# Attention RNN, routed expert FFN, two attention blocks and a feed-forward layer

A Trainium2 kernel in raw Bass, and a series of changes to it. Each change is traced through the code, then its result is given.

The kernel programs all engines by hand in one block and orders them with named semaphores; `Tally` turns each engine's own increments into waits per loop round. After a setup phase that transposes and folds weights through eight PSUM banks, a loop of `CH` = 4 chunks runs 16 RNN steps per stage while the previous chunk's 33 expert units are interleaved at fixed gaps. In each unit TensorE fills gate and up banks, ScalarE takes the tanh, VectorE multiplies, GPSIMD applies the routing coefficient (`k_half` in the last unit), and TensorE accumulates the down projection in `bank(5)`, which VectorE adds to `xT` at the end of the stage. A loop over 16 batch pairs then runs two attention blocks, and a loop over 4 chunks runs the feed-forward layer and stores the output. Scratch buffers such as `ga`, `gu`, `hid` and `x1c` are reused from unit to unit or round to round, so each reuse needs a wait on the earlier reader.

## The inputs

The reference program's inputs, by name, type and shape:

~~~text
x: float32 [32, 64, 128]
cond_1024: float32 [32, 128]
ctx_1024: float32 [32, 64, 128]
L0_xcond_W_attn: float32 [64, 256]
L0_xcond_b_attn: float32 [64]
L0_xcond_W_comb: float32 [128, 256]
L0_xcond_b_comb: float32 [128]
L0_xcond_W_ih: float32 [128, 128]
L0_xcond_b_ih: float32 [128]
L0_xcond_W_hh: float32 [128, 128]
L0_xcond_b_hh: float32 [128]
L0_xcond_W_out: float32 [128, 128]
L0_xcond_b_out: float32 [128]
L0_ffn_router_w: float32 [64, 128]
L0_ffn_e_bias: float32 [64]
L0_ffn_Wg: float32 [64, 128, 64]
L0_ffn_Wu: float32 [64, 128, 64]
L0_ffn_Wd: float32 [64, 64, 128]
L0_ffn_SWg: float32 [128, 128]
L0_ffn_SWu: float32 [128, 128]
L0_ffn_SWd: float32 [128, 128]
L1_xcond_attn1_wq: float32 [128, 1024]
L1_xcond_attn1_wk: float32 [128, 1024]
L1_xcond_attn1_wv: float32 [128, 1024]
L1_xcond_attn1_wo: float32 [1024, 128]
L1_xcond_attn1_bo: float32 [128]
L1_xcond_attn2_wq: float32 [128, 1024]
L1_xcond_attn2_wk: float32 [128, 1024]
L1_xcond_attn2_wv: float32 [128, 1024]
L1_xcond_attn2_wo: float32 [1024, 128]
L1_xcond_attn2_bo: float32 [128]
L1_xcond_ff_w1: float32 [128, 1024]
L1_xcond_ff_b1: float32 [1024]
L1_xcond_ff_w2: float32 [512, 128]
L1_xcond_ff_b2: float32 [128]
L1_xcond_norm1_w: float32 [128, 256]
L1_xcond_norm1_b: float32 [256]
L1_xcond_norm2_w: float32 [128, 256]
L1_xcond_norm2_b: float32 [256]
L1_xcond_norm3_w: float32 [128, 256]
L1_xcond_norm3_b: float32 [256]
L1_ffn_weight: float32 [128, 128]
L1_ffn_disha: float32 [64, 128]
~~~

## The kernel

This version passes the check below. Parts that the changes do not touch are left out, as marked.

~~~python
from contextlib import ExitStack
import concourse.bass as bass
from concourse import mybir
F32 = mybir.dt.float32
F16 = mybir.dt.float16
ALU = mybir.AluOpType
ACT = mybir.ActivationFunctionType
AX_X = mybir.AxisListType.X
P = 128
EPS = 1e-5
SPLIT = 4097.0
TAKEN = -3.0e38
IDLE_GAPS = 4
class Tally:
    def __init__(self, engine, sem, per):
        self.engine, self.sem, self.per = engine, sem, per
        self.base, self.n = 0, 0
    def round(self, k):
        assert self.n in (0, self.per), (self.n, self.per)
        self.base, self.n = k * self.per, 0
    def end(self):
        assert self.n == self.per, (self.n, self.per)
    def mark(self, ins):
        ins.then_inc(self.sem, 1)
        self.n += 1
    def settle(self, ins):
        self.mark(ins)
        self.engine.wait_ge(self.sem, self.base + self.n)
def build(nc, ins, out):
    B, T, D = ins["x"].shape
    L = ins["ctx_1024"].shape[1]
    E, _, I = ins["L0_ffn_Wg"].shape
    TL = P // B
    NT = T // TL
    CH = 4
    TPC = NT // CH
    SPC = T // CH
    CT = SPC * B
    PAIRS = E // 2
    NPAIR = B // 2
    G = 8
    GE = E // G
    TOPG = 4
    DH = 64
    H = ins["L1_xcond_attn1_wq"].shape[1] // DH
    HP = H // 2
    FC = ins["L1_xcond_ff_w2"].shape[0] // P
    assert D == P and L == 64 and I == 64 and CT == 512 and H == 16 and TPC == 4
    ctx = ExitStack()
    with ctx:
        def sb(name, shape, dt=F32):
            return ctx.enter_context(nc.sbuf_tensor(name, shape, dt))
        def sem(name):
            return ctx.enter_context(nc.semaphore(name))
# ... lines 55 to 89 left out
        M = [sb(f"M{a}", [P, H, P]) for a in range(2)]
# ... lines 91 to 170 left out
        PT = wu_f[:, 2048:3072].rearrange("p (b r d) -> p b r d", b=2, d=P)
        OT = wu_f[:, 3072:4096].rearrange("p (h b q) -> p h b q", b=2, q=64)
        ps = ctx.enter_context(nc.psum_tensor("ps", [P, 8, 512], F32))
        s = {n: sem(n) for n in (
            "consts_ready", "waited_apart", "pick_ready", "x_in", "rnn_w_in", "ctx_in", "moe_w_in", "att_w_in", "qk_in", "norm_in", "out_stored",
            "setup_ps", "setup_dve", "setup_act", "dve_setup", "den0_ready", "den_ready", "xn_ready", "pool_chain", "exact_ready",
            "xnc_ready", "logits_ready", "nmax_ready", "exp_ready", "diag_ready", "eT_ready", "eb_ready",
            "comb_ps_ready", "comb_ready", "hn_ready", "h_ready", "rnn_dve",
            "wout_ps", "flags_ready", "cnt_ready", "stats_ready", "rstd_ready", "norm_ready", "tr_ready",
            "x1T_ready", "xn2T_ready", "router_ps", "ez_ready", "coef_ready", "coefT_ps", "coefT_ready",
            "pro_dve", "gu_ps", "cb_ps", "th_ready", "cb_ready", "gu_ready", "hid_ready", "y_ready", "x2_ready",
            "unit_dve",
            "a_slices", "a_x2T", "a_xin", "a_stats", "a_rstd", "a_norm", "a_nT", "a_hT", "a_Gps", "a_Gdve", "a_Gact",
            "a_Vps", "a_V", "a_Sps", "a_sub", "a_exp", "a_rsum", "a_P", "a_PTps", "a_PT", "a_Ops", "a_O",
            "a_Wps", "a_dve", "a_pool", "vbd_zero",
            "f_stats", "f_rstd", "f_norm", "f_nT", "f_hT", "f_up", "f_gelu", "f_hid", "f_down", "f_nT2", "f_n2", "f_last", "f_dve", "f_pool", "f_out")}
        def apart(eng):
            eng.sem_inc(s["waited_apart"], 1)
        def bank(i):
            return ps[:, i, :]
        groups = []
        def tr(in_):
            return ("t", in_)
# ... lines 194 to 210 left out
        N_RNN = len(groups)
# ... lines 212 to 216 left out
        for a in range(2):
            for g in range(4):
                heads = range(8 * (g // 2) + g % 2, 8 * (g // 2) + 8, 2)
                groups.append(("none", [((h % 8 // 2) * P, ("m", big[64 * (h % 2):64 * (h % 2) + 64, 2 * a, h // 2, :],
                                                       big[64 * (h % 2):64 * (h % 2) + 64, 2 * a + 1, h // 2, :]))
                                        for h in heads],
                               M[a][:, heads[0]:heads[-1] + 1:2, :], N_RNN + 8 - 1))
        n_norm = len(groups)
        groups.append(("norm_in", [(j * B, ("m", norm_w[:, j // 2, (j % 2) * P:(j % 2 + 1) * P], condT))
                                   for j in range(6)], ss[:, :, :].rearrange("p a b -> p (a b)"), 2))
        N_SETUP = len(groups)
        def evacuated(eng, g):
            eng.wait_ge(s["setup_act"] if g % 2 else s["setup_dve"], g // 2 + 1)
        def width(items):
            last, what = items[-1]
            n = what[1].shape[0] if what[0] == "t" else what[2].shape[-1]
            return last + n
        def evac(eng, copy, g, post=None):
            need, items, dst, _ = groups[g]
            eng.wait_ge(s["setup_ps"], g + 1)
            src = bank(g % 8)[:, 0:width(items)]
            if len(dst.shape) == 3:
                src = src.rearrange("p (a b) -> p a b", b=P)
            copy(dst, src).then_inc(s["setup_act"] if g % 2 else s["setup_dve"], 1)
        GAPS = IDLE_GAPS * SPC
        PRO = {0: 0, 1: 1, 3: 2, 5: 3, 7: 4, 9: 5, 12: 6}
        UNITS = PAIRS + 1
        U0, U1 = 13, 60
        unit_gap = [U0 + (n * (U1 - U0)) // (UNITS - 1) for n in range(UNITS)]
        units_at = {g: [n for n in range(UNITS) if unit_gap[n] == g] for g in range(GAPS + 4)}
        block = ctx.enter_context(nc.Block())
        @block.sync
        def _(sp):
            xv = ins["x"].rearrange("b (n t) d -> t b n d", t=TL)
            for tl in range(TL):
                sp.dma_start(xtok[tl * B:(tl + 1) * B, :, :], xv[tl]).then_inc(s["x_in"], 16)
            for a in range(2):
                sp.dma_start(ctx_tok[a * L:(a + 1) * L, :, :],
                             ins["ctx_1024"].rearrange("(j a) l d -> a l j d", a=2)[a]).then_inc(s["ctx_in"], 16)
            for a in range(2):
                for j, w in enumerate(("wq", "wk")):
                    sp.dma_start(raw_qk[:, 2 * a + j, :], ins[f"L1_xcond_attn{a + 1}_{w}"]).then_inc(s["qk_in"], 16)
            sp.dma_start(wg[:, :, :], ins["L0_ffn_Wg"].rearrange("e h i -> h e i")).then_inc(s["moe_w_in"], 16)
            for sbuf, name in ((swg, "L0_ffn_SWg"), (swu, "L0_ffn_SWu"), (swd, "L0_ffn_SWd")):
                sp.dma_start(sbuf[:, :], ins[name]).then_inc(s["moe_w_in"], 16)
            evacuated(sp, N_SETUP - 1)
            evacuated(sp, N_SETUP - 2)
            sp.dma_start(wu[:, :, :], ins["L0_ffn_Wu"].rearrange("e h i -> h e i")).then_inc(s["moe_w_in"], 16)
            for a in range(2):
                sp.dma_start(wd[a * I:(a + 1) * I, :, :],
                             ins["L0_ffn_Wd"].rearrange("(n a) i h -> a i n h", a=2)[a]).then_inc(s["moe_w_in"], 16)
            for a in range(2):
                sp.dma_start(wv[a][:, :], ins[f"L1_xcond_attn{a + 1}_wv"]).then_inc(s["att_w_in"], 16)
                for half in range(2):
                    view = ins[f"L1_xcond_attn{a + 1}_wo"].rearrange("(r A s d) n -> A s d r n", A=2, s=2, d=DH)
                    for t in range(2):
                        sp.dma_start(wo[a][half * DH:(half + 1) * DH, t::2, :], view[half, t])\
                          .then_inc(s["att_w_in"], 16)
                sp.dma_start(bo_row[a][:, :], ins[f"L1_xcond_attn{a + 1}_bo"].unsqueeze(0)).then_inc(s["att_w_in"], 16)
            sp.dma_start(w1[:, :], ins["L1_xcond_ff_w1"]).then_inc(s["att_w_in"], 16)
            sp.dma_start(w2[:, :, :], ins["L1_xcond_ff_w2"].rearrange("(c p) n -> p c n", p=P)).then_inc(s["att_w_in"], 16)
            sp.dma_start(b1c[:, :], ins["L1_xcond_ff_b1"].rearrange("(c p) -> p c", p=P),
                         allow_slow_non_contiguous=True).then_inc(s["att_w_in"], 16)
            sp.dma_start(b2_row[:, :], ins["L1_xcond_ff_b2"].unsqueeze(0)).then_inc(s["att_w_in"], 16)
            outv = out.rearrange("b t d -> (b t) d").rearrange("(n p) d -> p n d", p=P)
            with sp.Fori(0, CH) as j:
                sp.wait_ge(s["f_out"], j + 1)
                sp.dma_start(outv[:, bass.ts(j, TPC), :], x2tok[:, bass.ts(j, TPC), :]).then_inc(s["out_stored"], 16)
            sp.wait_ge(s["out_stored"], 16 * CH)
        ATT_DMAS = 2 * (1 + 4 + 1) + 4
        RNN_DMAS = 16
        MOE_DMAS = 7
        NORM_DMAS = 6
        @block.gpsimd
        def _(pool):
            chain = [0]
            def settle(ins_):
                chain[0] += 1
                ins_.then_inc(s["pool_chain"], 1)
                pool.wait_ge(s["pool_chain"], chain[0])
            for m in (ident, ident16):
                settle(nc.gpsimd.memset(m[:, :], 0.0))
# ... lines 299 to 322 left out
            nc.gpsimd.memset(ones_row[:, :], 1.0).then_inc(s["consts_ready"], 2)
            pool.wait_ge(s["den0_ready"], 1)
            half_b = k_half.broadcast_to([P, NT])
            nc.gpsimd.tensor_tensor(den, var, half_b, ALU.pow).then_inc(s["den0_ready"], 1)
            def pool_chunk(k, c):
                c0 = c * TPC
                def tok(t):
                    return t[:, bass.ds(c0, TPC), :]
                def col(v):
                    return v[:, bass.ds(c0, TPC)].unsqueeze(2).broadcast_to([P, TPC, P])
                qh, ql, p, w, t, u, e = (ex[:, i, :].rearrange("p (n d) -> p n d", d=P) for i in range(7))
                q = tok(xn)
                split_b = k_split.unsqueeze(2).broadcast_to([P, TPC, P])
                add, sub, mul = ALU.add, ALU.subtract, ALU.mult
                for o, a, b, op in ((t, q, split_b, mul), (u, t, q, sub), (qh, t, u, sub), (ql, q, qh, sub),
                                    (p, q, col(den), mul), (t, qh, col(den_hi), mul), (t, t, p, sub),
                                    (w, qh, col(den_lo), mul), (t, t, w, add), (w, ql, col(den_hi), mul),
                                    (t, t, w, add), (w, ql, col(den_lo), mul), (t, t, w, add),
                                    (e, tok(cen), p, sub), (e, e, t, sub), (e, e, col(rden), mul)):
                    k.settle(nc.gpsimd.tensor_tensor(o, a, b, op))
                    apart(pool)
                k.mark(nc.gpsimd.tensor_tensor(tok(cen), q, e, add))
            pool.wait_ge(s["xn_ready"], 1)
            ex_t = Tally(pool, s["exact_ready"], 17)
            with pool.Fori(0, CH) as c:
                ex_t.round(c)
                pool_chunk(ex_t, c)
                ex_t.end()
            pool.wait_ge(s["exact_ready"], CH * 17)
            pool.wait_ge(s["setup_ps"], N_RNN)
            settle(nc.gpsimd.memset(pick, 0.0))
            for half in range(2):
                view = pick[half * E:(half + 1) * E].rearrange("p n (a i) -> p n a i", a=2)
                nc.gpsimd.affine_select(out=view, in_=view, compare_op=ALU.not_equal, fill=1.0, base=0,
                                        pattern=[[-2, PAIRS], [-1, 2], [0, I]], channel_multiplier=1)\
                  .then_inc(s["pick_ready"], 1)
            pool.wait_ge(s["pick_ready"], 2)
            def stage(m):
                t = Tally(pool, s["rstd_ready"], 2)
                t.round(m)
                pool.wait_ge(s["stats_ready"], m + 1)
                t.settle(nc.gpsimd.tensor_tensor(rstd[:, :], mv[:, :, 1], k_eps.broadcast_to([P, TPC]), ALU.add))
                t.mark(nc.gpsimd.tensor_tensor(rstd[:, :], rstd[:, :], k_rsqrt.broadcast_to([P, TPC]), ALU.pow))
                for n in range(UNITS):
                    done = m * UNITS + n
                    pool.wait_ge(s["gu_ready"], done + 1)
                    if n < PAIRS:
                        pool.wait_ge(s["cb_ready"], m * PAIRS + n + 1)
                    if n >= 2:
                        pool.wait_ge(s["y_ready"], done - 1)
                    other = cbs[:, n % 2, :] if n < PAIRS else k_half.broadcast_to([P, CT])
                    nc.gpsimd.tensor_tensor(hid[:, n % 2, :], gu[:, n % 2, :], other, ALU.mult)\
                      .then_inc(s["hid_ready"], 1)
            stage(0)
            with pool.Fori(1, CH) as m:
                stage(m)
            pool.wait_ge(s["y_ready"], CH * UNITS)
            nc.gpsimd.memset(Vbd[:, :, :, :], 0.0).then_inc(s["vbd_zero"], 1)
            with pool.Fori(0, NPAIR) as i:
                t = Tally(pool, s["a_pool"], 3)
                t.round(i)
                for n in range(3):
                    pool.wait_ge(s["a_stats"], i * 3 + n + 1)
                    t.settle(nc.gpsimd.tensor_tensor(arstd[:, :], amv[:, 1:2], k_eps, ALU.add))
                    nc.gpsimd.tensor_tensor(arstd[:, :], arstd[:, :], k_rsqrt, ALU.pow).then_inc(s["a_rstd"], 1)
                    if n > 0:
                        for b in range(2):
                            pool.wait_ge(s["a_rsum"], i * 4 + (n - 1) * 2 + b + 1)
                            nc.gpsimd.tensor_tensor(Pn[:, b, :, :], Pm[:, b, :, :],
                                                    asum[:, b, :].unsqueeze(2).broadcast_to([P, HP, 64]), ALU.mult)\
                              .then_inc(s["a_P"], 1)
            with pool.Fori(0, CH) as j:
                t = Tally(pool, s["f_pool"], 2)
                t.round(j)
                for n in range(2):
                    pool.wait_ge(s["f_stats"], j * 2 + n + 1)
                    t.settle(nc.gpsimd.tensor_tensor(rstd[:, :], mv[:, :, 1], k_eps.broadcast_to([P, TPC]), ALU.add))
                    nc.gpsimd.tensor_tensor(rstd[:, :], rstd[:, :], k_rsqrt.broadcast_to([P, TPC]), ALU.pow)\
                      .then_inc(s["f_rstd"], 1)
        @block.scalar
        def _(act):
# ... lines 404 to 423 left out
            def setup(g):
                evac(act, copy, g)
            for g in range(1, N_SETUP, 2):
                setup(g)
            def rnn_exp(t):
                act.wait_ge(s["nmax_ready"], t + 1)
                nc.scalar.activation(e_sb[:, :], bank(6)[0:B, 0:2 * L], ACT.Exp, bias=nmax[:, :],
                                     accum_out=esum[:, :]).then_inc(s["exp_ready"], 1)
            def rnn_tanh(t, st):
                act.wait_ge(s["hn_ready"], t + 1)
                nc.scalar.activation(Hc[:, st, :], bank(7)[:, 64:64 + B], ACT.Tanh, bias=bh[:, :])\
                  .then_inc(s["h_ready"], 1)
            def xn_chunk(k):
                if not isinstance(k, int):
                    act.wait_ge(s["hn_ready"], k * SPC)
                nc.scalar.copy(xnc[:, :], xnT[:, bass.ds(k * CT, CT)]).then_inc(s["xnc_ready"], 1)
            def part(m, p):
                if p == 3:
                    act.wait_ge(s["tr_ready"], 2 * m + 1)
                    nc.scalar.copy(xT[:, :, bass.ds(m * SPC, SPC)].rearrange("p b t -> p t b"),
                                   bank(1).rearrange("p (t b) -> p t b", b=B)).then_inc(s["x1T_ready"], 1)
                elif p == 4:
                    act.wait_ge(s["router_ps"], m + 1)
                    nc.scalar.activation(ez[:, :, :], bank(0)[:, 0:TPC * E].rearrange("p (n e) -> p n e", e=E),
                                         ACT.Exp, scale=-1.0).then_inc(s["ez_ready"], 1)
                elif p == 6:
                    act.wait_ge(s["coefT_ps"], m + 1)
                    nc.scalar.copy(coefT[:, :], bank(4)[:, 0:256].bitcast(F16)).then_inc(s["coefT_ready"], 1)
            def unit(m, n):
                done = m * UNITS + n
                act.wait_ge(s["gu_ps"], done + 1)
                if n >= 2:
                    act.wait_ge(s["gu_ready"], done - 1)
                nc.scalar.activation(th[:, n % 2, :], bank(n % 2), ACT.Tanh, scale=0.5).then_inc(s["th_ready"], 1)
                if n < PAIRS:
                    act.wait_ge(s["cb_ps"], m * PAIRS + n + 1)
                    if n >= 2:
                        act.wait_ge(s["hid_ready"], done - 1)
                    nc.scalar.copy(cbs[:, n % 2, :], bank(4)).then_inc(s["cb_ready"], 1)
            def stage(k, rnn, moe):
                if rnn:
                    xn_chunk(k)
                for gap in range(GAPS):
                    st, place = divmod(gap, IDLE_GAPS)
                    if rnn:
                        if place == 0:
                            rnn_exp(k * SPC + st)
                        elif place == 3:
                            rnn_tanh(k * SPC + st, st)
                    if moe:
                        if gap in PRO:
                            part(k - 1, PRO[gap])
                        for n in units_at[gap]:
                            unit(k - 1, n)
            evacuated(act, 2)
            nc.scalar.copy(Hc[:, SPC - 1, :], condT).then_inc(s["h_ready"], 1)
            evacuated(act, N_RNN - 1)
            evacuated(act, N_RNN - 2)
            stage(0, True, False)
            with act.Fori(1, CH) as k:
                stage(k, True, True)
            stage(CH, False, True)
            with act.Fori(0, NPAIR) as i:
                act.wait_ge(s["x2_ready"], CH)
                nc.scalar.copy(x2s[:, :], xT[:, :, :].rearrange("p b t -> p (b t)")[:, bass.ts(i, P)]).then_inc(s["a_slices"], 1)
                nc.scalar.copy(ctxs[:, :], ctxT[:, bass.ts(i, P)]).then_inc(s["a_slices"], 1)
                act.wait_ge(s["vbd_zero"], 1)
                for a in range(2):
# ... lines 492 to 507 left out
                    for b in range(2):
                        act.wait_ge(s["a_PTps"], q * 2 + b + 1)
                        nc.scalar.copy(PT[:, b, :, :], bank(4 + b).rearrange("p (r x) -> p r x", x=P)).then_inc(s["a_PT"], 1)
            with act.Fori(0, CH) as j:
                for c in range(FC):
                    act.wait_ge(s["f_up"], j * 2 * FC + 2 * c + 2)
# ... lines 514 to 518 left out
        def _(dve):
            V = nc.vector
            chain = [0]
            def settle(ins_):
                chain[0] += 1
                ins_.then_inc(s["dve_setup"], 1)
                dve.wait_ge(s["dve_setup"], chain[0])
# ... lines 526 to 541 left out
            sc = ex[:, 0:4, :].rearrange("p a b -> p (a b)")
            for c in range(CH):
                settle(V.tensor_tensor_scan(sc[:, c * CT:(c + 1) * CT], blockmask[:, :], xn_flat[:, c * CT:(c + 1) * CT],
                                            0.0, mul, add))
# ... lines 546 to 553 left out
            def split(hi, lo, a, t, u):
                settle(V.tensor_scalar(t, a, SPLIT, None, mul))
                settle(V.tensor_tensor(u, t, a, sub))
                settle(V.tensor_tensor(hi, t, u, sub))
                settle(V.tensor_tensor(lo, a, hi, sub))
# ... lines 559 to 577 left out
            def setup(g):
                evac(dve, V.tensor_copy, g)
            for g in range(0, N_SETUP, 2):
                setup(g)
            settle(V.tensor_tensor(bh[:, :], b2col[:, 0:1], b2col[:, 1:2], add))
            dve.wait_ge(s["norm_in"], 16 * 8)
            evacuated(dve, 2)
            settle(V.tensor_tensor(w_eff[:, :], w_T2[:, P:2 * P], dd[:, :], add))
            rt = Tally(dve, s["rnn_dve"], SPC)
            pt = Tally(dve, s["pro_dve"], 84)
            ut = Tally(dve, s["unit_dve"], UNITS)
            def rnn(t, place):
                if place == 0:
                    dve.wait_ge(s["logits_ready"], t + 1)
                    V.tensor_reduce(nmax[:, :], bank(6)[0:B, 0:L], AX_X, ALU.max, negate=True)\
                     .then_inc(s["nmax_ready"], 1)
                elif place == 1:
                    dve.wait_ge(s["exp_ready"], t + 1)
                    rt.settle(V.reciprocal(rsum[:, :], esum[:, :]))
                    V.tensor_scalar(diag[:, :], ident[0:B, 0:B], rsum[:, :], 2.0, mul, mul)\
                     .then_inc(s["diag_ready"], 1)
                    dve.wait_ge(s["eT_ready"], t + 1)
                    V.tensor_tensor(eb[:, :], bank(7)[:, 0:B], ebmask[:, :], mul).then_inc(s["eb_ready"], 1)
                elif place == 2:
                    dve.wait_ge(s["comb_ps_ready"], t + 1)
                    V.tensor_scalar(comb[:, :], bank(6)[:, 128:128 + B], bcomb[:, :], 0.0, add, ALU.max)\
                     .then_inc(s["comb_ready"], 1)
            def part(m, p):
# ... lines 606 to 618 left out
                elif p == 2:
                    dve.wait_ge(s["cnt_ready"], m + 1)
                    pt.settle(V.tensor_scalar(keep[:, :], bank(2)[:, 0:TPC], 0.0, None, ALU.is_equal))
                    dve.wait_ge(s["wout_ps"], m + 1)
                    dve.wait_ge(s["exact_ready"], CH * 17)
                    for t in range(TPC):
                        pt.mark(V.scalar_tensor_tensor(x1c[:, t, :], bank(0)[:, t * P:(t + 1) * P], keep[:, t:t + 1],
# ... lines 626 to 673 left out
                        pt.mark(V.max(top8[:, t, :], masked[:, t, :]))
                    dve.wait_ge(s["pro_dve"], pt.base + pt.n)
                    apart(dve)
                    for t in range(TPC):
                        pt.mark(V.match_replace(left[:, t, :], top8[:, t, :], masked[:, t, :], TAKEN))
                    dve.wait_ge(s["pro_dve"], pt.base + pt.n)
                    pt.settle(V.scalar_tensor_tensor(coef[:, :, :].rearrange("p n e -> p (n e)"),
                                                     left[:, :, :].rearrange("p n e -> p (n e)"), TAKEN / 2,
                                                     score[:, :, :].rearrange("p n e -> p (n e)"), ALU.is_lt, mul))
                    pt.settle(V.tensor_reduce(csum[:, :], coef[:, :, :], AX_X, add))
                    pt.settle(V.tensor_scalar(csum[:, :], csum[:, :], 1e-20, None, add))
                    pt.settle(V.reciprocal(csum[:, :], csum[:, :]))
                    pt.settle(V.tensor_scalar(csum[:, :], csum[:, :], 2.5 * 0.5, None, mul))
                    pt.settle(V.tensor_tensor(coef[:, :, :], coef[:, :, :],
                                              csum[:, :].unsqueeze(2).broadcast_to([P, TPC, E]), mul))
                    pt.settle(V.tensor_copy(coef2[:, :, 0, :], coef[:, :, :]))
                    V.tensor_tensor(coef2[:, :, 1, :], coef[:, :, :], coef2[:, :, 0, :], sub).then_inc(s["coef_ready"], 1)
            def unit(m, n):
                done = m * UNITS + n
                dve.wait_ge(s["th_ready"], done + 1)
                if not (isinstance(done, int) and done == 0):
                    dve.wait_ge(s["gu_ready"], done)
                ut.settle(V.scalar_tensor_tensor(ga[:, :], th[:, n % 2, :], 1.0, bank(n % 2), add, mul))
                if n >= 2:
                    dve.wait_ge(s["hid_ready"], done - 1)
                V.tensor_tensor(gu[:, n % 2, :], ga[:, :], bank(2 + n % 2), mul).then_inc(s["gu_ready"], 1)
            def stage(k, rnn_on, moe):
                if rnn_on:
                    rt.round(k)
                if moe:
                    pt.round(k - 1)
                    ut.round(k - 1)
                for gap in range(GAPS + 1):
                    st, place = divmod(gap, IDLE_GAPS)
                    if rnn_on and gap < GAPS:
                        rnn(k * SPC + st, place)
                    if moe:
                        if gap in PRO:
                            part(k - 1, PRO[gap])
                        for n in units_at.get(gap - 1, []):
                            unit(k - 1, n)
                if moe:
                    m = k - 1
                    dve.wait_ge(s["y_ready"], (m + 1) * UNITS)
                    dst = xT[:, :, bass.ds(m * SPC, SPC)].rearrange("p b t -> p t b")
                    dve.wait_ge(s["x1T_ready"], m + 1)
                    V.tensor_tensor(dst, dst, bank(5).rearrange("p (t b) -> p t b", b=B), add)\
                     .then_inc(s["x2_ready"], 1)
            stage(0, True, False)
            with dve.Fori(1, CH) as k:
                stage(k, True, True)
            stage(CH, False, True)
            evacuated(dve, n_norm)
            for j in range(6):
                last = V.tensor_scalar(ss[:, j, :], ss[:, j, :], norm_b[:, j:j + 1], 1.0 if j % 2 == 0 else 0.0, add, add)
                settle(last)
            at = Tally(dve, s["a_dve"], 15)
            with dve.Fori(0, NPAIR) as i:
                at.round(i)
                dve.wait_ge(s["a_x2T"], i + 1)
                x2ps = bank(0)[:, 0:P]
                x2 = x2tok[:, bass.ds(i, 1), :].rearrange("p n d -> p (n d)")
                at.settle(V.tensor_copy(x2, x2ps))
                def stats_of(x, n):
                    at.settle(V.bn_stats(ast[:, :], x))
                    apart(dve)
                    V.bn_aggr(amv[:, :], ast[:, :]).then_inc(s["a_stats"], 1)
                    dve.wait_ge(s["a_rstd"], i * 3 + n + 1)
                stats_of(x2ps, 0)
                at.settle(V.tensor_scalar(xin[:, :], x2ps, amv[:, 0:1], arstd[:, :], sub, mul))
                a2 = a2tok[:, bass.ds(i, 1), :].rearrange("p n d -> p (n d)")
                for a, (res, new) in enumerate(((xin[:, :], r1[:, :]), (r1[:, :], a2))):
                    q = i * 2 + a
                    stats_of(res, a + 1)
                    V.tensor_scalar(nrm[:, :], res, amv[:, 0:1], arstd[:, :], sub, mul).then_inc(s["a_norm"], 1)
                    dve.wait_ge(s["a_nT"], q + 1)
                    for b in range(2):
# ... lines 751 to 757 left out
                    for b in range(2):
                        dve.wait_ge(s["a_Sps"], q * 2 + b + 1)
                        S = bank(2 + b).rearrange("p (h k) -> p h k", k=64)
                        at.settle(V.tensor_reduce(amax[:, b, :], S, AX_X, ALU.max))
                        V.tensor_tensor(Pm[:, b, :, :], S, amax[:, b, :].unsqueeze(2).broadcast_to([P, HP, 64]), sub)\
                         .then_inc(s["a_sub"], 1)
                    for b in range(2):
                        dve.wait_ge(s["a_exp"], q * 2 + b + 1)
                        at.settle(V.tensor_reduce(asum[:, b, :], Pm[:, b, :, :], AX_X, add))
                        V.reciprocal(asum[:, b, :], asum[:, b, :]).then_inc(s["a_rsum"], 1)
                    for b in range(2):
                        dve.wait_ge(s["a_Ops"], q * 2 + b + 1)
                        V.tensor_copy(OT[:, :, b, :], bank(6 + b).rearrange("p (h x) -> p h x", x=64)).then_inc(s["a_O"], 1)
                    dve.wait_ge(s["a_Wps"], q + 1)
                    last = V.tensor_tensor(new, bank(1)[:, 128:256], res, add)
                    if a == 0:
                        at.settle(last)
                    else:
                        at.mark(last)
                dve.wait_ge(s["a_dve"], at.base + at.n)
                at.end()
            ft = Tally(dve, s["f_dve"], 18)
            with dve.Fori(0, CH) as j:
                ft.round(j)
                a2 = a2tok[:, bass.ts(j, TPC), :]
                x2 = x2tok[:, bass.ts(j, TPC), :]
                def norm4(n, src):
                    for t in range(TPC):
                        ft.mark(V.bn_stats(stats[:, t, :], src[:, t, :]))
                    dve.wait_ge(s["f_dve"], ft.base + ft.n)
                    apart(dve)
                    for t in range(TPC):
                        last = V.bn_aggr(mv[:, t, :], stats[:, t, :])
                        if t < TPC - 1:
                            ft.mark(last)
                    last.then_inc(s["f_stats"], 1)
                    dve.wait_ge(s["f_rstd"], j * 2 + n + 1)
                    for t in range(TPC):
                        V.tensor_scalar(xn2c[:, t, :], src[:, t, :], mv[:, t, 0:1], rstd[:, t:t + 1], sub, mul)\
                         .then_inc(s["f_norm"], 1)
                ft.settle(V.tensor_copy(x1c[:, :, :], a2))
                norm4(0, x1c)
                dve.wait_ge(s["f_nT"], j + 1)
                v8 = bank(0).rearrange("p (b t) -> p b t", t=T)
                h8 = xn2T[:, :].rearrange("p (b t) -> p b t", t=T)
                ft.settle(V.tensor_tensor(h8, v8, ss[:, 4, bass.ds(j * 8, 8)].unsqueeze(2).broadcast_to([P, 8, T]), mul))
                V.tensor_tensor(h8, h8, ss[:, 5, bass.ds(j * 8, 8)].unsqueeze(2).broadcast_to([P, 8, T]), add)\
                 .then_inc(s["f_hT"], 1)
                for c in range(FC):
                    dve.wait_ge(s["f_gelu"], j * FC + c + 1)
                    V.scalar_tensor_tensor(hid4[:, c, :], bank(c), b1c[:, c:c + 1], th4[:, c, :], add, mul)\
                     .then_inc(s["f_hid"], 1)
                dve.wait_ge(s["f_down"], j + 1)
                x1f = x1c[:, :, :].rearrange("p n d -> p (n d)")
                ft.settle(V.tensor_tensor(x1f, bank(4), x1f, add))
                ft.settle(V.tensor_tensor(x1c[:, :, :], x1c[:, :, :], x2, add))
                norm4(1, x1c)
                dve.wait_ge(s["f_last"], j + 1)
                V.tensor_tensor(x2, x1c[:, :, :], bank(6).rearrange("p (n d) -> p n d", d=P), add)\
                 .then_inc(s["f_out"], 1)
                dve.wait_ge(s["f_out"], j + 1)
                ft.end()
        @block.tensor
        def _(pe):
            mm = nc.tensor.matmul
            need = {"rnn_w_in": 16 * 15, "ctx_in": 32, "xn_ready": 1, "qk_in": 64,
                    "norm_in": 16 * 8}
            def setup(g):
                what, items, dst, after = groups[g]
                if what != "none":
                    pe.wait_ge(s[what], need[what])
                if after is not None:
                    evacuated(pe, after)
                    evacuated(pe, after - 1)
                if g >= 8:
                    evacuated(pe, g - 8)
                for n, (col, item) in enumerate(items):
                    if item[0] == "t":
                        in_ = item[1]
                        k = in_.shape[0]
                        last = nc.tensor.transpose(bank(g % 8)[:, col:col + k], in_, ident[0:k, 0:k])
                    else:
                        last = mm(bank(g % 8)[:, col:col + item[2].shape[-1]], item[1], item[2], start=True, stop=True)
                last.then_inc(s["setup_ps"], 1)
            pe.wait_ge(s["consts_ready"], 2)
            for g in range(N_SETUP):
                setup(g)
            evacuated(pe, N_SETUP - 1)
            evacuated(pe, N_SETUP - 2)
            def rnn(t, st, place):
                h_prev = Hc[:, (st - 1) % SPC, :]
                xs = xnc[:, st * B:(st + 1) * B]
                logits, comb_ps = bank(6)[0:B, 0:2 * L], bank(6)[:, 128:128 + B]
                eT, hn = bank(7)[:, 0:B], bank(7)[:, 64:64 + B]
                if place == 0:
                    if st == 0:
                        pe.wait_ge(s["xnc_ready"], (t + 1) if isinstance(t, int) else kk[0] + 1)
                    mm(logits, xs, w_attnT[:, 0, :], start=True, stop=False)
                    mm(logits, ones_row[0:1, 0:B], battn_row[:, :], start=False, stop=False)
                    pe.wait_ge(s["h_ready"], t + 1)
                    mm(logits, h_prev, w_attnT[:, 1, :], start=False, stop=True).then_inc(s["logits_ready"], 1)
                elif place == 1:
                    pe.wait_ge(s["diag_ready"], t + 1)
                    mm(eT, e_sb[:, :], diag[:, :], start=True, stop=True).then_inc(s["eT_ready"], 1)
                elif place == 2:
                    mm(comb_ps, w_T[:, 0, :], xs, start=True, stop=False)
                    pe.wait_ge(s["eb_ready"], t + 1)
                    for j in range(NPAIR):
                        last = mm(comb_ps[:, 2 * j:2 * j + 2], encC[:, j, :], eb[:, 2 * j:2 * j + 2],
                                  start=False, stop=(j == NPAIR - 1))
                    last.then_inc(s["comb_ps_ready"], 1)
                else:
                    mm(hn, w_T[:, 3, :], h_prev, start=True, stop=False)
                    pe.wait_ge(s["comb_ready"], t + 1)
                    mm(hn, w_T[:, 2, :], comb[:, :], start=False, stop=True).then_inc(s["hn_ready"], 1)
# ... lines 873 to 903 left out
            def unit(m, n):
                done = m * UNITS + n
                if n == 0:
                    pe.wait_ge(s["ez_ready"], m + 1)
                    pe.wait_ge(s["x1T_ready"], m + 1)
                    pe.wait_ge(s["moe_w_in"], 16 * MOE_DMAS)
                if n >= 2:
                    pe.wait_ge(s["gu_ready"], done - 1)
                a, b = (wg[:, 2 * n:2 * n + 2, :].rearrange("p e i -> p (e i)"),
                        wu[:, 2 * n:2 * n + 2, :].rearrange("p e i -> p (e i)")) if n < PAIRS else (swg[:, :], swu[:, :])
                mm(bank(n % 2), a, xn2T[:, :], start=True, stop=True)
                mm(bank(2 + n % 2), b, xn2T[:, :], start=True, stop=True).then_inc(s["gu_ps"], 1)
                if n < PAIRS:
                    if n == 0:
                        pe.wait_ge(s["coefT_ready"], m + 1)
                        pe.wait_ge(s["pick_ready"], 2)
                    else:
                        pe.wait_ge(s["cb_ready"], m * PAIRS + n)
                    mm(bank(4), pick[:, n, :], coefT[:, :],
                       start=True, stop=True).then_inc(s["cb_ps"], 1)
            def down(m, n):
                pe.wait_ge(s["hid_ready"], m * UNITS + n + 1)
                if n == 0 and not (isinstance(m, int) and m == 0):
                    pe.wait_ge(s["x2_ready"], m)
                mm(bank(5), wd[:, n, :] if n < PAIRS else swd[:, :], hid[:, n % 2, :],
                   start=(n == 0), stop=(n == UNITS - 1)).then_inc(s["y_ready"], 1)
            def stage(k, rnn_on, moe):
                kk[0] = k
                for gap in range(GAPS + 2):
                    st, place = divmod(gap, IDLE_GAPS)
                    if rnn_on and gap < GAPS:
                        rnn(k * SPC + st, st, place)
                    if moe:
                        if gap in PRO:
                            part(k - 1, PRO[gap])
                        for n in units_at.get(gap - 2, []):
                            down(k - 1, n)
                        for n in units_at[gap]:
                            unit(k - 1, n)
            stage(0, True, False)
            with pe.Fori(1, CH) as k:
                stage(k, True, True)
            stage(CH, False, True)
            pe.wait_ge(s["x2_ready"], CH)
            pe.wait_ge(s["att_w_in"], 16 * ATT_DMAS)
            with pe.Fori(0, NPAIR) as i:
                pe.wait_ge(s["a_slices"], i * 2 + 2)
                nc.tensor.transpose(bank(0)[:, 0:P], x2s[:, :], ident[:, :]).then_inc(s["a_x2T"], 1)
                for a in range(2):
                    q = i * 2 + a
                    src = hT if a == 0 else ctxs
                    pe.wait_ge(s["a_norm"], q + 1)
                    nc.tensor.transpose(bank(1)[:, 0:P], nrm[:, :], ident[:, :]).then_inc(s["a_nT"], 1)
                    pe.wait_ge(s["a_hT"], q * 2 + 2)
                    for g in range(4):
                        for h in range(4):
                            last = mm(bank(2 + g)[:, h * P:(h + 1) * P], M[a][:, 4 * g + h, :], hT[:, :],
                                      start=True, stop=True)
                        last.then_inc(s["a_Gps"], 1)
                    for v in range(2):
                        last = mm(bank(6 + v), src[:, :], wv[a][:, v * 512:(v + 1) * 512], start=True, stop=True)
                    last.then_inc(s["a_Vps"], 1)
                    pe.wait_ge(s["a_Gdve"], q * 2 + 2)
                    pe.wait_ge(s["a_Gact"], q * 2 + 2)
# ... lines 968 to 995 left out
                    last.then_inc(s["a_Wps"], 1)
            with pe.Fori(0, CH) as j:
                pe.wait_ge(s["f_norm"], j * 2 * TPC + TPC)
                for t in range(TPC):
# ... lines 1000 to 1021 left out
_OUT = (32, 64, 128)
def kernel(**inputs):
# ... lines 1024 to 1028 left out
    for name, value in inputs.items():
        a = np.ascontiguousarray(value)
        arrays[f"in_{name}"] = a
        aps[name] = nc.dram_tensor(f"in_{name}", a.shape, mybir.dt.from_np(a.dtype), kind="ExternalInput").ap()
    out = nc.dram_tensor("out_x", _OUT, F32, kind="ExternalOutput").ap()
# ... lines 1034 to 1037 left out
~~~

## The check

Each version is built for the chip and then run in the instruction-level simulator with its race detector on. The run must end, and the outputs must be finite and agree with the reference within bounds. A version can fail by a data race (a PSUM bank conflict among them), a semaphore race, a deadlock, NaN or inf, wrong values, a read of memory that it has not written, or a refusal by the build. The simulator fills memory that was never written with NaN and refuses most reads of bytes that still belong to an earlier tile.

## Change 1, to the kernel above

~~~diff
--- before.py
+++ after.py
@@ -691,7 +691,7 @@
             def unit(m, n):
                 done = m * UNITS + n
                 dve.wait_ge(s["th_ready"], done + 1)
-                if not (isinstance(done, int) and done == 0):
+                if n > 0:
                     dve.wait_ge(s["gu_ready"], done)
                 ut.settle(V.scalar_tensor_tensor(ga[:, :], th[:, n % 2, :], 1.0, bank(n % 2), add, mul))
                 if n >= 2:
@@ -714,6 +714,7 @@
                             unit(k - 1, n)
                 if moe:
                     m = k - 1
+                    dve.wait_ge(s["gu_ready"], (m + 1) * UNITS)
                     dve.wait_ge(s["y_ready"], (m + 1) * UNITS)
                     dst = xT[:, :, bass.ds(m * SPC, SPC)].rearrange("p b t -> p t b")
                     dve.wait_ge(s["x1T_ready"], m + 1)
@@ -923,8 +924,6 @@
                        start=True, stop=True).then_inc(s["cb_ps"], 1)
             def down(m, n):
                 pe.wait_ge(s["hid_ready"], m * UNITS + n + 1)
-                if n == 0 and not (isinstance(m, int) and m == 0):
-                    pe.wait_ge(s["x2_ready"], m)
                 mm(bank(5), wd[:, n, :] if n < PAIRS else swd[:, :], hid[:, n % 2, :],
                    start=(n == 0), stop=(n == UNITS - 1)).then_inc(s["y_ready"], 1)
             def stage(k, rnn_on, moe):
@@ -944,7 +943,6 @@
             with pe.Fori(1, CH) as k:
                 stage(k, True, True)
             stage(CH, False, True)
-            pe.wait_ge(s["x2_ready"], CH)
             pe.wait_ge(s["att_w_in"], 16 * ATT_DMAS)
             with pe.Fori(0, NPAIR) as i:
                 pe.wait_ge(s["a_slices"], i * 2 + 2)
~~~

The change limits the vector `unit` wait on `gu_ready` to `n > 0`, adds a `gu_ready` wait before the stage-end add, and deletes both tensor-engine waits on `x2_ready`. Two things are to be checked: whether the add's read of `bank(5)` is ordered before the next stage's first `down` writes it, and whether a stage's last read of `ga` is complete before the next stage's first `unit` overwrites it.

For m = 1, `down(m, 0)` waits for `hid_ready` at 34, since `UNITS` is 33. GPSIMD's 34th product issues after `pool.wait_ge(s["gu_ready"], done + 1)`, and the 34th `gu_ready` increment sits on VectorE's multiply in `unit(1, 0)`, queued behind the add that reads `bank(5)`. The Trainium skill's PSUM page gives VectorE a strict FIFO queue and fires updates on completion, so the read is over before the `start=True` matmul. Ahead of attention, ScalarE's `act.wait_ge(s["x2_ready"], CH)` precedes both `a_slices` increments that TensorE awaits before its first write.

`ga` is read by the multiply that carries `gu_ready`. Units 0 to 32 are all queued by gap 61 of a VectorE stage, so the new wait asks for 33, 66, 99 and 132, counts made by earlier instructions. The next `unit(m, 0)` follows that wait on VectorE, and units 1 to 32 keep their wait at `done`. The first stage has no earlier unit, so every overwrite of `ga` comes after the completed read.

Verdict: it passes the check.

Result: the version passed the check.

## Change 2, to the kernel above

~~~diff
--- before.py
+++ after.py
@@ -18,8 +18,6 @@
     def round(self, k):
         assert self.n in (0, self.per), (self.n, self.per)
         self.base, self.n = k * self.per, 0
-    def end(self):
-        assert self.n == self.per, (self.n, self.per)
     def mark(self, ins):
         ins.then_inc(self.sem, 1)
         self.n += 1
@@ -347,16 +345,13 @@
             with pool.Fori(0, CH) as c:
                 ex_t.round(c)
                 pool_chunk(ex_t, c)
-                ex_t.end()
             pool.wait_ge(s["exact_ready"], CH * 17)
-            pool.wait_ge(s["setup_ps"], N_RNN)
             settle(nc.gpsimd.memset(pick, 0.0))
             for half in range(2):
                 view = pick[half * E:(half + 1) * E].rearrange("p n (a i) -> p n a i", a=2)
                 nc.gpsimd.affine_select(out=view, in_=view, compare_op=ALU.not_equal, fill=1.0, base=0,
                                         pattern=[[-2, PAIRS], [-1, 2], [0, I]], channel_multiplier=1)\
                   .then_inc(s["pick_ready"], 1)
-            pool.wait_ge(s["pick_ready"], 2)
             def stage(m):
                 t = Tally(pool, s["rstd_ready"], 2)
                 t.round(m)
@@ -691,8 +686,6 @@
             def unit(m, n):
                 done = m * UNITS + n
                 dve.wait_ge(s["th_ready"], done + 1)
-                if not (isinstance(done, int) and done == 0):
-                    dve.wait_ge(s["gu_ready"], done)
                 ut.settle(V.scalar_tensor_tensor(ga[:, :], th[:, n % 2, :], 1.0, bank(n % 2), add, mul))
                 if n >= 2:
                     dve.wait_ge(s["hid_ready"], done - 1)
@@ -727,7 +720,7 @@
             for j in range(6):
                 last = V.tensor_scalar(ss[:, j, :], ss[:, j, :], norm_b[:, j:j + 1], 1.0 if j % 2 == 0 else 0.0, add, add)
                 settle(last)
-            at = Tally(dve, s["a_dve"], 15)
+            at = Tally(dve, s["a_dve"], 4 + 2 * (2 + 2 + 1))
             with dve.Fori(0, NPAIR) as i:
                 at.round(i)
                 dve.wait_ge(s["a_x2T"], i + 1)
@@ -775,8 +768,7 @@
                     else:
                         at.mark(last)
                 dve.wait_ge(s["a_dve"], at.base + at.n)
-                at.end()
-            ft = Tally(dve, s["f_dve"], 18)
+            ft = Tally(dve, s["f_dve"], 2 * (4 + 3) + 1 + 1 + 1)
             with dve.Fori(0, CH) as j:
                 ft.round(j)
                 a2 = a2tok[:, bass.ts(j, TPC), :]
@@ -815,8 +807,6 @@
                 dve.wait_ge(s["f_last"], j + 1)
                 V.tensor_tensor(x2, x1c[:, :, :], bank(6).rearrange("p (n d) -> p n d", d=P), add)\
                  .then_inc(s["f_out"], 1)
-                dve.wait_ge(s["f_out"], j + 1)
-                ft.end()
         @block.tensor
         def _(pe):
             mm = nc.tensor.matmul
@@ -842,8 +832,8 @@
             pe.wait_ge(s["consts_ready"], 2)
             for g in range(N_SETUP):
                 setup(g)
-            evacuated(pe, N_SETUP - 1)
-            evacuated(pe, N_SETUP - 2)
+            evacuated(pe, N_RNN - 1)
+            evacuated(pe, N_RNN - 2)
             def rnn(t, st, place):
                 h_prev = Hc[:, (st - 1) % SPC, :]
                 xs = xnc[:, st * B:(st + 1) * B]
~~~

The change removes `Tally.end` and several waits, lowers the tensor engine's post-setup waits to `N_RNN`, and rewrites the `a_dve` and `f_dve` counts as sums. Two things are to be checked: whether each rewritten `Tally` count equals the marks its loop body makes per round, and whether every setup read of memory shared with `pick` is ordered before the `memset` of `pick`.

The printed lines of a pair round mark `at` three times before the loop over `a` and six times for each `a`, 15 in all; the new sum is 14. A feed-forward round marks `ft` 1 + 7 + 1 + 1 + 1 + 7 = 18 times; the new sum is 17. Both counts run short from the second round. The `memset` of `pick` keeps no wait on a TensorE count, but it stands behind 4 × 17 GPSIMD operations.

The break comes sooner. The eight `M[a]` groups follow `N_RNN` with consecutive indices, so `bank(g % 8)` puts one on bank 6, where g is even and VectorE copies it out. The `norm_in` group waits only for the first of those copies, whose bank it reuses; the new waits stop at `N_RNN - 1`. The last copy out of bank 6 is covered by no TensorE wait before `rnn`. `rnn` at t = 0 then writes `logits` into `bank(6)` once `xnc_ready` is 1, which ScalarE sets after `evacuated` waits that stop at `N_RNN - 1`. Write and read share a bank unordered, in stage 0, before any attention or feed-forward round.

Verdict: it fails with a data race.

Result: the version failed with a data race.

~~~text
PsumBankConflict: PSUM bank conflict (core 0): PE WRITE(ps) and the earlier DVE READ(ps) both use PSUM bank 6, partitions 0-31, and nothing orders them: the earlier instruction is DVE instruction #63 and engine PE is only synchronized with DVE instructions through #59. Two engines may not access one 2048-byte PSUM bank within the same 32-partition quadrant at the same time, reads included and whether or not their bytes overlap (here partitions 0-127 on DVE and 0-31 on PE): the bank is one single-ported RAM per partition and the hardware does not arbitrate. On trn2 the NEFF runs to completion and NRT reports TRAINIUM_NC_ERROR_TYPE_PSUM_COLLISION (NRT_EXEC_COMPLETED_WITH_ERR, code 1004), a colliding read can return corrupted data and a colliding Activation or DVE write is mostly dropped; measured for every pairing of a PE write, an Activation read or write and a DVE read or write in one block, clean across quadrants and across banks. Order the two with a semaphore wait, or put them on different banks. (neuron-cc's scheduler fences such pairs, in a pass concourse does not run; Tile serializes the accesses to each PSUM bank.)
[cut]
~~~

## Change 3, to the kernel above

~~~diff
--- before.py
+++ after.py
@@ -923,8 +923,6 @@
                        start=True, stop=True).then_inc(s["cb_ps"], 1)
             def down(m, n):
                 pe.wait_ge(s["hid_ready"], m * UNITS + n + 1)
-                if n == 0 and not (isinstance(m, int) and m == 0):
-                    pe.wait_ge(s["x2_ready"], m)
                 mm(bank(5), wd[:, n, :] if n < PAIRS else swd[:, :], hid[:, n % 2, :],
                    start=(n == 0), stop=(n == UNITS - 1)).then_inc(s["y_ready"], 1)
             def stage(k, rnn_on, moe):
@@ -944,7 +942,6 @@
             with pe.Fori(1, CH) as k:
                 stage(k, True, True)
             stage(CH, False, True)
-            pe.wait_ge(s["x2_ready"], CH)
             pe.wait_ge(s["att_w_in"], 16 * ATT_DMAS)
             with pe.Fori(0, NPAIR) as i:
                 pe.wait_ge(s["a_slices"], i * 2 + 2)
~~~

The change deletes the tensor engine's two waits on `x2_ready`, one before a stage's first `down` matmul and one before the attention loop. Two things are to be checked: whether `hid_ready` orders the vector add's read of `bank(5)` before the next stage's `start=True` matmul into it, and whether `a_slices` orders the attention loop's first tensor-engine writes after the last stage's `x2_ready` add.

With `UNITS` = 33 and m = 1, `pe.wait_ge(s["hid_ready"], m * UNITS + n + 1)` asks for 34 at n = 0. GPSIMD's 34th product issues after `pool.wait_ge(s["gu_ready"], done + 1)`, which is 34 too. That increment belongs to VectorE's multiply in `unit(1, 0)`, issued at gap 14 of the stage that follows the add reading `bank(5)`. The Trainium skill's PSUM page states that VectorE's queue is strict FIFO and that an engine's updates fire on completion, so count 34 means the add has read the bank. The matmul with `start=True` comes after it.

Each stage-end add raises `x2_ready` once, four times for m = 0 to 3. ScalarE's pair loop opens with `act.wait_ge(s["x2_ready"], CH)` and then makes the copies `x2s` and `ctxs`, each adding 1 to `a_slices`. TensorE's loop opens with `pe.wait_ge(s["a_slices"], i * 2 + 2)`, 2 in the first trip. The transpose into `bank(0)` and the later matmuls into `bank(2 + g)`, bank 5 included, stand behind that wait, so they follow the last add.

Verdict: it passes the check.

Result: the version passed the check.

## Change 4, to the kernel above

~~~diff
--- before.py
+++ after.py
@@ -691,7 +691,7 @@
             def unit(m, n):
                 done = m * UNITS + n
                 dve.wait_ge(s["th_ready"], done + 1)
-                if not (isinstance(done, int) and done == 0):
+                if n > 0:
                     dve.wait_ge(s["gu_ready"], done)
                 ut.settle(V.scalar_tensor_tensor(ga[:, :], th[:, n % 2, :], 1.0, bank(n % 2), add, mul))
                 if n >= 2:
@@ -940,11 +940,12 @@
                             down(k - 1, n)
                         for n in units_at[gap]:
                             unit(k - 1, n)
+                if moe:
+                    pe.wait_ge(s["x2_ready"], k)
             stage(0, True, False)
             with pe.Fori(1, CH) as k:
                 stage(k, True, True)
             stage(CH, False, True)
-            pe.wait_ge(s["x2_ready"], CH)
             pe.wait_ge(s["att_w_in"], 16 * ATT_DMAS)
             with pe.Fori(0, NPAIR) as i:
                 pe.wait_ge(s["a_slices"], i * 2 + 2)
~~~

The change limits the vector `unit` wait on `gu_ready` to `n > 0` and replaces the tensor engine's final `x2_ready` wait with one at the end of every `moe` stage. Two things are to be checked: whether the previous stage's last read of `ga` is complete before `unit` with `n == 0` overwrites it, and whether `x2_ready` can reach `k` without later tensor-engine work.

The last reader of `ga` in a stage is the multiply of unit 32, which raises `gu_ready` to 33(m + 1). GPSIMD's product for that unit waits for this very count, `pool.wait_ge(s["gu_ready"], done + 1)`. TensorE's `down(m, 32)` waits for that product in `hid_ready`, and its matmul raises `y_ready` to 33(m + 1). VectorE ends the stage with `dve.wait_ge(s["y_ready"], (m + 1) * UNITS)`, so it passes only with the multiply complete. The next `unit(m, 0)` follows on VectorE, and its overwrite of `ga` is ordered.

In the stage of `k`, m is `k - 1`, and its add is the k-th to raise `x2_ready`. The add needs `y_ready` at 33k and `x1T_ready` at k. TensorE queues its last `down` at gap 62 of 0 to 65 and its last RNN step at gap 63, both ahead of the new wait, and `unit(k - 1, 0)` has already awaited `x1T_ready` at k. The count arrives without later TensorE work, and at `k` = `CH` the wait is for 4, as before attention.

Verdict: it passes the check.

Result: the version passed the check.

## Change 5, on top of change 3

~~~diff
--- before.py
+++ after.py
@@ -714,6 +714,7 @@
                             unit(k - 1, n)
                 if moe:
                     m = k - 1
+                    dve.wait_ge(s["gu_ready"], (m + 1) * UNITS)
                     dve.wait_ge(s["y_ready"], (m + 1) * UNITS)
                     dst = xT[:, :, bass.ds(m * SPC, SPC)].rearrange("p b t -> p t b")
                     dve.wait_ge(s["x1T_ready"], m + 1)
@@ -815,7 +816,6 @@
                 dve.wait_ge(s["f_last"], j + 1)
                 V.tensor_tensor(x2, x1c[:, :, :], bank(6).rearrange("p (n d) -> p n d", d=P), add)\
                  .then_inc(s["f_out"], 1)
-                dve.wait_ge(s["f_out"], j + 1)
                 ft.end()
         @block.tensor
         def _(pe):
~~~

The change adds a vector wait on `gu_ready` before the stage-end add into `xT` and removes the vector wait on `f_out` that closes each feed-forward round. Two things are to be checked: whether the final add's read of `x1c` is complete before the next round's copy overwrites `x1c`, and whether that add's read of `bank(6)` is ordered before the tensor engine next writes `bank(6)`.

A feed-forward round ends with `V.tensor_tensor(x2, x1c[:, :, :], bank(6).rearrange("p (n d) -> p n d", d=P), add)`, which reads all 512 columns of `x1c` and raises `f_out` on completion. VectorE's next instruction is the following round's `ft.settle(V.tensor_copy(x1c[:, :, :], a2))`, which writes those columns. `ft.end()` and `ft.round(j)` add no wait, and `settle` waits behind the copy, not before it. With the `f_out` wait gone, nothing makes the copy await the add's completion, at each of three hand-overs between 4 rounds: a write unordered after a read. The Trainium skill's VectorE page calls the flush after each op a start-to-start gap and not a data-visibility fence; the race detector finds no awaited completion.

TensorE's next round opens with `pe.wait_ge(s["f_norm"], j * 2 * TPC + TPC)`, 12 at j = 1. Round 0 supplies 8, and counts 9 to 12 come from `norm4(0, x1c)`, behind the add in VectorE's strict FIFO queue. `bank(6)` is safe, so the break is at `x1c`.

Verdict: it fails with a data race.

Result: the version failed with a data race.

~~~text
RaceCondition: Single-core race (core 0)
WRITE(ex) without proper synchronization with prior op READ(ex) which is DVE instruction #1701, but this WRITE is only synchronized with DVE instructions through #1700.
Prior Instruction I-3403 : DVE TensorTensor wait:S[f_last]>=R[DVE_tmp_3334] out=[dt.float32@xn_set:R[DVE_tmp_3378][[2048, 128], [1, 512]]] in=[dt.float32@ex_set:[[3584, 128], [1, 512]], dt.float32@ps_set+3072:[[4096, 128], [1, 512]]] op=AluOpType.add  update:S[f_out]++1
Current Instruction I-3299 : DVE TensorCopy out=[dt.float32@ex_set:[[3584, 128], [1, 512]]] in=[dt.float32@cen_set:R[DVE_tmp_3306][[2048, 128], [1, 512]]]  update:S[f_dve]++1
~~~

## Change 6, on top of change 1

~~~diff
--- before.py
+++ after.py
@@ -816,7 +816,6 @@
                 dve.wait_ge(s["f_last"], j + 1)
                 V.tensor_tensor(x2, x1c[:, :, :], bank(6).rearrange("p (n d) -> p n d", d=P), add)\
                  .then_inc(s["f_out"], 1)
-                dve.wait_ge(s["f_out"], j + 1)
                 ft.end()
         @block.tensor
         def _(pe):
@@ -924,6 +923,8 @@
                        start=True, stop=True).then_inc(s["cb_ps"], 1)
             def down(m, n):
                 pe.wait_ge(s["hid_ready"], m * UNITS + n + 1)
+                if n == 0 and not (isinstance(m, int) and m == 0):
+                    pe.wait_ge(s["x2_ready"], m)
                 mm(bank(5), wd[:, n, :] if n < PAIRS else swd[:, :], hid[:, n % 2, :],
                    start=(n == 0), stop=(n == UNITS - 1)).then_inc(s["y_ready"], 1)
             def stage(k, rnn_on, moe):
~~~

The change removes the vector wait on `f_out` at the end of each feed-forward round and puts an `x2_ready` wait before the first `down` matmul of every stage after the first. Two things are to be checked: whether the final add's read of `x1c` is ordered before the next round's copy into `x1c`, and whether `x2_ready` can reach `m` before `down(m, 0)` issues.

`x1c` holds `TPC` = 4 tiles of 128 columns. The final add of round j reads all of them and carries `.then_inc(s["f_out"], 1)`; the first VectorE instruction of round j + 1 is `ft.settle(V.tensor_copy(x1c[:, :, :], a2))`, which overwrites them. Between the two stand `ft.end()` and `ft.round(j)`, which emit no wait. The nearest wait before the add, on `f_last`, says nothing about the add's completion, and the copy's own `f_dve` wait comes after the copy. Nothing makes VectorE await the add, so round 1's write to `x1c` is unordered against round 0's read. The race detector requires the completion to be awaited, and the flush after each op is no such wait.

`x2_ready` reaches m with VectorE's add for chunk m - 1. That add needs `gu_ready` and `y_ready` at 33m, whose `down` calls TensorE queued in its preceding stage, and `x1T_ready` at m, already awaited by `unit(m - 1, 0)`. Thus `down(m, 0)` is released, and the run reaches the race on `x1c`.

Verdict: it fails with a data race.

Result: the version failed with a data race.

~~~text
RaceCondition: Single-core race (core 0)
WRITE(ex) without proper synchronization with prior op READ(ex) which is DVE instruction #1701, but this WRITE is only synchronized with DVE instructions through #1700.
Prior Instruction I-3401 : DVE TensorTensor wait:S[f_last]>=R[DVE_tmp_3332] out=[dt.float32@xn_set:R[DVE_tmp_3376][[2048, 128], [1, 512]]] in=[dt.float32@ex_set:[[3584, 128], [1, 512]], dt.float32@ps_set+3072:[[4096, 128], [1, 512]]] op=AluOpType.add  update:S[f_out]++1
Current Instruction I-3297 : DVE TensorCopy out=[dt.float32@ex_set:[[3584, 128], [1, 512]]] in=[dt.float32@cen_set:R[DVE_tmp_3304][[2048, 128], [1, 512]]]  update:S[f_dve]++1
~~~
